# Filler matmuls between the groups of the tensor engine's walk, with a list of groups that skip them

A Trainium2 kernel in raw Bass, reviewed for correctness before it was run.

## The reference

~~~python
import numpy as np
import jax
import jax.numpy as jnp
def _softmax(x, axis=-1):
    return jax.nn.softmax(x, axis=axis)
def _gelu(x):
    return jax.nn.gelu(x, approximate=True)
def _silu(x):
    return jax.nn.silu(x)
def _sigmoid(x):
    return jax.nn.sigmoid(x)
def _layernorm(x, axis=-1, eps=1e-05):
    m = jnp.mean(x, axis=axis, keepdims=True)
    v = jnp.var(x, axis=axis, keepdims=True)
    return (x - m) / jnp.sqrt(v + eps)
def _scatter_add(tgt, idx, src, axis=0):
    return tgt.at[idx].add(src)
def _segment_sum(src, seg, n):
    return jax.ops.segment_sum(src, seg, n)
kernel_name = 'mk_gnn_preln_d1_gnn_r8_a946c1'
def setup_inputs(seed: int=0):
    np.random.seed(seed)
    _w = jnp.asarray
    def _rec_inputs():
        import jax
        import jax.numpy as jnp
        _gk = jax.random.key(seed)
        x = -0.0002117 + 1 * jax.random.normal(jax.random.fold_in(_gk, 1), (12500, 256), jnp.float32)
        _s = jax.random.randint(jax.random.fold_in(_gk, 2), (100000,), 0, 12500, jnp.int32)
        _d = jax.random.randint(jax.random.fold_in(_gk, 3), (100000,), 0, 12500, jnp.int32)
        _loop = jnp.arange(12500, dtype=jnp.int32)
        src = jnp.concatenate([_s, _d, _loop])
        dst = jnp.concatenate([_d, _s, _loop])
        _o = jnp.argsort(dst, stable=True)
        src = src[_o]
        dst = dst[_o]
        return (x, src, dst)
    x, src, dst = _rec_inputs()
    def _L0_gnn_setup():
        import jax, jax.numpy as jnp
        import numpy as np
        N = 12500
        E = 200000
        D = 256
        BN_EPS = 1e-05
        def _batchnorm(x, gamma, beta):
            mu = jnp.mean(x, axis=0)
            var = jnp.var(x, axis=0)
            return (x - mu) * jax.lax.rsqrt(var + BN_EPS) * gamma + beta
        def _gin_conv(x, src, dst, n, W1, b1, gamma, beta, W2, b2):
            agg = jax.ops.segment_sum(x[src], dst, num_segments=n)
            h = x + agg
            h = jax.nn.relu(_batchnorm(h @ W1 + b1, gamma, beta))
            return jax.nn.relu(h @ W2 + b2)
        key = jax.random.key(seed)
        ks = jax.random.split(key, 8)
        x = jax.random.normal(ks[0], (N, D), dtype=jnp.float32)
        edge_index = jax.random.randint(ks[1], (2, E), 0, N, dtype=jnp.int64)
        s = 0.02
        inp = {'x': x, 'edge_index': edge_index, 'g0': jnp.ones((D,), jnp.float32), 'b0': jnp.zeros((D,), jnp.float32), 'W1a': jax.random.normal(ks[2], (D, D), jnp.float32) * s, 'b1a': jnp.zeros((D,), jnp.float32), 'g1': jnp.ones((D,), jnp.float32), 'bt1': jnp.zeros((D,), jnp.float32), 'W1b': jax.random.normal(ks[3], (D, D), jnp.float32) * s, 'b1b': jnp.zeros((D,), jnp.float32), 'W2a': jax.random.normal(ks[4], (D, D), jnp.float32) * s, 'b2a': jnp.zeros((D,), jnp.float32), 'g2': jnp.ones((D,), jnp.float32), 'bt2': jnp.zeros((D,), jnp.float32), 'W2b': jax.random.normal(ks[5], (D, D), jnp.float32) * s, 'b2b': jnp.zeros((D,), jnp.float32)}
        return inp
    _L0_gnn_all = _L0_gnn_setup()
    _L0_gnn_in = {k: v for k, v in _L0_gnn_all.items() if k in ('g0', 'b0', 'W1a', 'b1a', 'g1', 'bt1', 'W1b', 'b1b', 'W2a', 'b2a', 'g2', 'bt2', 'W2b', 'b2b')}
    del _L0_gnn_all
    return {'x': x, 'src': src, 'dst': dst, 'L0_gnn_g0': _L0_gnn_in['g0'], 'L0_gnn_b0': _L0_gnn_in['b0'], 'L0_gnn_W1a': _L0_gnn_in['W1a'], 'L0_gnn_b1a': _L0_gnn_in['b1a'], 'L0_gnn_g1': _L0_gnn_in['g1'], 'L0_gnn_bt1': _L0_gnn_in['bt1'], 'L0_gnn_W1b': _L0_gnn_in['W1b'], 'L0_gnn_b1b': _L0_gnn_in['b1b'], 'L0_gnn_W2a': _L0_gnn_in['W2a'], 'L0_gnn_b2a': _L0_gnn_in['b2a'], 'L0_gnn_g2': _L0_gnn_in['g2'], 'L0_gnn_bt2': _L0_gnn_in['bt2'], 'L0_gnn_W2b': _L0_gnn_in['W2b'], 'L0_gnn_b2b': _L0_gnn_in['b2b']}
def reference(x, src, dst, L0_gnn_g0, L0_gnn_b0, L0_gnn_W1a, L0_gnn_b1a, L0_gnn_g1, L0_gnn_bt1, L0_gnn_W1b, L0_gnn_b1b, L0_gnn_W2a, L0_gnn_b2a, L0_gnn_g2, L0_gnn_bt2, L0_gnn_W2b, L0_gnn_b2b):
    import jax
    import jax.numpy as jnp
    def _L0_gnn_ref(x, edge_index, g0, b0, W1a, b1a, g1, bt1, W1b, b1b, W2a, b2a, g2, bt2, W2b, b2b):
        import jax, jax.numpy as jnp
        import numpy as np
        N = 12500
        E = 200000
        D = 256
        BN_EPS = 1e-05
        def _batchnorm(x, gamma, beta):
            mu = jnp.mean(x, axis=0)
            var = jnp.var(x, axis=0)
            return (x - mu) * jax.lax.rsqrt(var + BN_EPS) * gamma + beta
        def _gin_conv(x, src, dst, n, W1, b1, gamma, beta, W2, b2):
            agg = jax.ops.segment_sum(x[src], dst, num_segments=n)
            h = x + agg
            h = jax.nn.relu(_batchnorm(h @ W1 + b1, gamma, beta))
            return jax.nn.relu(h @ W2 + b2)
        n = x.shape[0]
        src, dst = (edge_index[0], edge_index[1])
        h = _batchnorm(x, g0, b0)
        h = _gin_conv(h, src, dst, n, W1a, b1a, g1, bt1, W1b, b1b)
        h = jax.nn.relu(h)
        h = _gin_conv(h, src, dst, n, W2a, b2a, g2, bt2, W2b, b2b)
        return jax.nn.relu(h)
    edge_index = jnp.stack([src, dst])
    h = jnp.maximum(_layernorm(x, axis=-1), 0.0)
    x = x + _L0_gnn_ref(h, edge_index, L0_gnn_g0, L0_gnn_b0, L0_gnn_W1a, L0_gnn_b1a, L0_gnn_g1, L0_gnn_bt1, L0_gnn_W1b, L0_gnn_b1b, L0_gnn_W2a, L0_gnn_b2a, L0_gnn_g2, L0_gnn_bt2, L0_gnn_W2b, L0_gnn_b2b)
    return x
_drawn_inputs = setup_inputs
def setup_inputs(seed=0):
    import zlib
    import numpy as np
    out = dict(_drawn_inputs(seed))
    spreads = {'L0_gnn_g0': (1.0, 0.2),
     'L0_gnn_b0': (0.0, 0.636),
     'L0_gnn_b1a': (0.0, 2.0),
     'L0_gnn_g1': (1.0, 0.536),
     'L0_gnn_bt1': (0.0, 0.516),
     'L0_gnn_b1b': (0.0, 0.1),
     'L0_gnn_b2a': (0.0, 2.0),
     'L0_gnn_g2': (1.0, 0.2),
     'L0_gnn_bt2': (0.0, 0.532),
     'L0_gnn_b2b': (0.0, 0.1)}
    factors = {}
    for name, (base, spread) in spreads.items():
        noise = np.random.default_rng([zlib.crc32(name.encode()), seed]).standard_normal(out[name].shape)
        drawn = base * np.exp(spread * noise) if base else spread * noise
        out[name] = jnp.asarray(drawn.astype(out[name].dtype))
    for name, factor in factors.items():
        out[name] = (out[name] * factor).astype(out[name].dtype)
    return out
~~~

## The kernel before

This version passed the check below.

Parts that the change does not touch are left out, as marked.

~~~python
import math
from contextlib import ExitStack
import concourse.bass as bass
from concourse import mybir
P = 128
N = 12500
D = 256
E = 212500
KC = D // P
LN_EPS = 1e-5
BN_EPS = 1e-5
NB = (N + P - 1) // P
NPAD = NB * P
LAST = N - (NB - 1) * P
CH = 7
NCH = NB // CH
LB = NCH // 2
NPAIR = NB // 2
PB = 4
G = 8
GE = G * P
NG = (E + GE - 1) // GE
TAIL = E - (NG - 1) * GE
R = 4
RW = 272
DP = 260
NALL = NG * NB
NC_G = (NG + P - 1) // P
FAR = 1.0e6
PLAIN = 24
FIRST = PLAIN * GE
STEP = 64
STRIDE = GE + STEP
REACH = 95
WIN = STRIDE + 2 * REACH
SHIFTS = 8
NGR = 197
NODES_PER_GROUP = GE * N / E
FIRST_NODE = FIRST * N / E
NODE_TOL = 32
BASE_MAX = float(N - 100)
LEAST = [max(STEP * (g - PLAIN) + FIRST_NODE - NODE_TOL - REACH, g * NODES_PER_GROUP - P) for g in range(NGR)]
MOST = [LEAST[g] + 2 * NODE_TOL + 2 ** SHIFTS for g in range(NGR)]
BLOCK_END = [max(g for g in range(NGR) if LEAST[g] < P * (b + 1)) for b in range(NB)]
BLOCKS_AFTER = [[b for b in range(NB) if BLOCK_END[b] == g] for g in range(NGR)]
BLOCKS_REACHED = [min(NB, int(MOST[g] // P) + 2) for g in range(NGR)]
SLOT = [g % R if g < NGR else R - 2 + (g - NGR) % 2 for g in range(NG)]
SLOT_BEFORE = [max([h for h in range(g) if SLOT[h] == SLOT[g]], default=None) for g in range(NG)]
QUADS = NGR // R
PREP_GROUPS = [(max(PLAIN, c * P), min(NGR, (c + 1) * P)) for c in range(NC_G)]
PREP_STAGES = SHIFTS + 8
PREP_AT = [{i + 2: i for i in range(PREP_STAGES)}, {2 * i + 40: i for i in range(PREP_STAGES)}]
assert NB % (2 * CH) == 0 and TAIL < GE and NG < NC_G * P
assert E - N + FIRST_NODE + NODE_TOL <= NGR * GE and STEP + 2 * REACH < 2 ** SHIFTS
assert len(BLOCKS_AFTER[NGR - 1]) == 2 and max(len(x) for x in BLOCKS_AFTER[:NGR - 1]) == 1
assert max(PREP_AT[0]) < PLAIN - R and max(PREP_AT[1]) < P - R
F32 = mybir.dt.float32
I32 = mybir.dt.int32
ALU = mybir.AluOpType
ACT = mybir.ActivationFunctionType
def build(nc, x, src, dst, g0, b0, W1a, b1a, g1, bt1, W1b, b1b, W2a, b2a, g2, bt2, W2b, b2b, out):
    tables = [nc.dram_tensor(f"node_rows_{i}", (NPAD, D), F32, kind="Internal").ap() for i in range(2)]
    layers = [(W1a, b1a, g1, bt1, W1b, b1b), (W2a, b2a, g2, bt2, W2b, b2b)]
    ctx = ExitStack()
    with ctx:
        def sb(name, shape, dt=F32):
            return ctx.enter_context(nc.sbuf_tensor(name, shape, dt))
        def pb(name, shape):
            return ctx.enter_context(nc.psum_tensor(name, shape, F32))
        def sem(name):
            return ctx.enter_context(nc.semaphore(name))
        acc = sb("acc", [P, (NB + 1) * DP])
        rows = sb("rows", [P, R * G * RW])
        def ring_rows(i, width):
            at = i * NC_G * (GE + 1)
            return rows[:, at:at + NC_G * width].rearrange("p (c e) -> p c e", e=width)
        dst_full = ring_rows(0, GE + 1)
        dst_given = dst_full[:, :, 0:GE]
        node_steps, src_rows, src_above = [ring_rows(i, GE) for i in range(1, 4)]
        edge_ints = sb("edge_ints", [P, NC_G * GE], I32)
        src_int = edge_ints[:, :].rearrange("p (c e) -> p c e", e=GE)
        src_all = edge_ints[:, 0:NG * G]
        window_ints = sb("window_ints", [P, NC_G * (GE + 1)], I32)
        dst_int = window_ints[:, :].rearrange("p (c e) -> p c e", e=GE + 1)
        dst_all = sb("dst_all", [P, NG * G])
        work = sb("work", [P, 2 * NC_G * GE])
        dst_rows = work[:, 0:NC_G * GE].rearrange("p (c e) -> p c e", e=GE)
        edge_tmp = work[:, NC_G * GE:2 * NC_G * GE].rearrange("p (c e) -> p c e", e=GE)
        node_major = work[:, 0:2 * D].rearrange("p (u f) -> p u f", f=D)
        scaled = work[:, 2 * D:4 * D].rearrange("p (u f) -> p u f", f=D)
        feat_major = work[:, 4 * D:(4 + CH) * D].rearrange("p (u k f) -> p u k f", k=KC, f=P)
        pre_relu = work[:, (4 + CH) * D:(6 + CH) * D].rearrange("p (u f) -> p u f", f=D)
        WIN_DST, WIN_TMP = 6 * D, 6 * D + WIN + 1
        work_ints = work[:, :].bitcast(I32)
        win_dst = work_ints[:, WIN_DST:WIN_DST + WIN + 1]
        win_tmp = work_ints[:, WIN_TMP:WIN_TMP + WIN]
        win_src = window_ints[:, 0:WIN]
        group_dst = work[:, WIN_DST:WIN_DST + GE]
        group_tmp = work[:, WIN_TMP:WIN_TMP + GE]
        group_src = window_ints[:, :].bitcast(F32)[:, 0:GE]
        onehot = sb("onehot", [P, 2, G, P])
        iota_row = sb("iota_row", [P, P])
        part_col = sb("part_col", [P, 1])
        ident = sb("ident", [P, P])
        ones = sb("ones", [P, P])
        block_start = sb("block_start", [P, NB])
        block_starts_next = sb("block_starts_next", [P, NB - 1])
        group_no = sb("group_no", [P, NC_G])
        first_block = sb("first_block", [P, NC_G])
        first_lane = sb("first_lane", [P, NC_G])
        first_node = sb("first_node", [P, 1], I32)
        first_node_col = sb("first_node_col", [P, 1])
        window_ends = sb("window_ends", [P, NC_G, 2], I32)
        ends_above = sb("ends_above", [P, NC_G, 2])
        node_line = sb("node_line", [P, 5, NC_G])
        window_base = sb("window_base", [P, NC_G])
        offset_col = sb("offset_col", [P, 3])
        regular = sb("regular", [P, 1])
        self_scale = sb("self_scale", [P, NB])
        self_tmp = sb("self_tmp", [P, NB])
        checks = sb("checks", [P, 8])
        check_sum = sb("check_sum", [P, 8])
        faults = sb("faults", [P, 1])
        keep = sb("keep", [P, 1])
        fold_from = sb("fold_from", [P, 1])
        group_base = sb("group_base", [P, NC_G])
        in_first = sb("in_first", [P, NG])
        in_second = sb("in_second", [P, NG])
        group_col = sb("group_col", [1, NG], I32)
        is_general = sb("is_general", [1, 1], I32)
        w_a = [sb(f"w_a{i}", [P, KC, D]) for i in range(2)]
        w_b = [sb(f"w_b{i}", [P, KC, D]) for i in range(2)]
        vec = sb("vec", [P, 8, KC])
        bias_b = [sb(f"bias_b{i}", [P, D]) for i in range(2)]
        ln_stats = sb("ln_stats", [P, CH, 6])
        ln_mv = sb("ln_mv", [P, LB, CH, 2])
        ln_var = sb("ln_var", [P, LB, CH])
        ln_root = sb("ln_root", [P, LB, CH])
        ln_half = sb("ln_half", [P, CH])
        ln_scale = sb("ln_scale", [P, LB, CH])
        ln_bias = sb("ln_bias", [P, LB, CH])
        bn_stats = sb("bn_stats", [P, KC, NB * 6])
        bn_mv = sb("bn_mv", [P, KC, 2])
# ... lines 144 to 154 left out
        mm_ps = [pb(f"mm_ps{i}", [P, 512]) for i in range(2)]
        set_ps = pb("set_ps", [P, 512])
        pair_ps = tr_ps + mm_ps
        x_loaded = [sem(f"x_loaded{i}") for i in range(LB)]
# ... lines 159 to 222 left out
        def x_slot(i):
            return rows[:, i * CH * D:(i + 1) * CH * D].rearrange("p (k f) -> p k f", f=D)
        def at(table, i):
            return table[0:1, bass.ds(i, 1)]
        def tile_of(slot, t, width):
            return rows[:, (slot * G + t) * RW:(slot * G + t) * RW + width]
        EDGE_PIECES = ((0, P), (P, 64), (P + 64, NG - 1 - P - 64), (NG - 1, 1))
        EDGE_DMAS = 2 * len(EDGE_PIECES) + 1 + 4
        LOW, REST, FULL = FIRST - REACH, P - PLAIN, NGR - 1 - P
        WINDOW_DMAS = (4, 4)
        CONST_DMAS = 6 + 8
        BN = 4
        POOL_LOADED = 4
        POOL_SETUP = 7
        SETUP_CHECKED = 19
        SETUP_LANES = SETUP_CHECKED + 3 + NC_G
        SETUP_FOLDED = SETUP_LANES + 4 + NC_G + 2
        PREP_ROUNDS = 5
        def landed(layer, g):
            before = layer * SLOT.count(SLOT[g]) + SLOT[0:g].count(SLOT[g])
            return (before + 1) * (16 * G)
        def edge_rows(of, at, step, n, width):
            return bass.AP(of.tensor, of.offset + at, [[step, n], [1, width]])
        block = ctx.enter_context(nc.Block())
        @block.sync
        def _(sp):
# ... lines 249 to 267 left out
            for i, (wa, _, _, _, wb, bb) in enumerate(layers):
                sp.dma_start(w_a[i][:, :, :], wa.rearrange("(k p) f -> p k f", p=P)).then_inc(consts_loaded, 16)
                sp.dma_start(w_b[i][:, :, :], wb.rearrange("(k p) f -> p k f", p=P)).then_inc(consts_loaded, 16)
                sp.dma_start(bias_b[i][:, :], bb.partition_broadcast(P)).then_inc(consts_loaded, 16)
            for i, v in enumerate((g0, b0, b1a, g1, bt1, b2a, g2, bt2)):
                sp.dma_start(vec[:, i, :], v.rearrange("(k p) -> p k", p=P),
                             allow_slow_non_contiguous=True).then_inc(consts_loaded, 16)
            sp.wait_ge(walk_ready, 1)
            for of, to, width in ((dst, win_dst, WIN + 1), (src, win_src, WIN)):
# ... lines 277 to 285 left out
            for c in range(NCH):
                store_rows(1, c, y_out, (c + 1) * CH)
            sp.wait_ge(groups_done, NG + NGR)
            def load_again(c):
                sp.dma_start(x_slot(c % 2), dram_chunk(x, c)).then_inc(x_again[c % 2], 16)
# ... lines 291 to 305 left out
        def _(pool):
# ... lines 307 to 310 left out
            pool.memset(block_of(NB - 1), 0.0).then_inc(pool_consts, 1)
            pool.iota(iota_row[:, :], [[1, P]], base=0, channel_multiplier=0, allow_small_or_imprecise_dtypes=True)
            pool.iota(part_col[:, :], [[1, 1]], base=0, channel_multiplier=1, allow_small_or_imprecise_dtypes=True)
            pool.iota(block_start[:, :], [[P, NB]], base=0, channel_multiplier=0, allow_small_or_imprecise_dtypes=True)
            pool.iota(group_no[:, :], [[P, NC_G]], base=0, channel_multiplier=1, allow_small_or_imprecise_dtypes=True)
            pool.memset(checks[:, :], 0.0)
            pool.memset(ones[:, :], 1.0)
# ... lines 318 to 322 left out
                done += 1
            pool.wait_ge(pool_consts, 2)
            setup(pool.tensor_scalar(ident[:, :], iota_row[:, :], part_col[:, 0:1], None, ALU.is_equal))
            setup(pool.tensor_scalar(block_starts_next[:, :], block_start[:, 0:NB - 1], float(P), None, ALU.add))
            pool.wait_ge(edges_loaded, 16 * EDGE_DMAS)
            setup(pool.tensor_copy(dst_full, dst_int[:, :, :]))
            setup(pool.tensor_copy(src_rows, src_int[:, :, :]))
            assert done == POOL_LOADED
            pool.wait_ge(pool_setup, done)
            setup(pool.tensor_tensor(node_steps, dst_given, dst_full[:, :, 1:GE + 1], ALU.subtract))
            setup(pool.tensor_tensor(src_above, src_rows, dst_given, ALU.subtract))
            pool.wait_ge(pool_setup, done)
            setup(pool.tensor_tensor(dst_rows, node_steps, node_steps, ALU.mult))
            assert done == POOL_SETUP
            pool.wait_ge(setup_done, SETUP_FOLDED - 2)
            pool.wait_ge(src_ready, 1)
            pool.memset(rows[:, :].rearrange("p (t w) -> p t w", w=RW)[:, :, D:D + 1], 1.0).then_inc(pool_consts, 1)
            pool.wait_ge(pool_consts, 3)
            def gather(layer):
                pool.wait_ge(table_stored, 16 * NCH * (layer + 1))
                for g in range(NG):
                    slot, before = SLOT[g], SLOT_BEFORE[g]
                    if layer == 0 and g in (PLAIN, P):
                        pool.wait_ge(src_plain, 1 if g == PLAIN else 2)
                    if before is not None:
                        pool.wait_ge(groups_done, layer * NG + before + 1)
                        if before >= NGR:
                            pool.wait_ge(slot_landed[slot], landed(layer, before))
                    elif layer and slot >= R - 2:
                        pool.wait_ge(slot_landed[slot], landed(0, max(h for h in range(NG) if SLOT[h] == slot)))
                    for j in range(G):
                        pool.indirect_dma_start(
                            tile_of(slot, j, D), None, tables[layer][:, :],
                            bass.IndirectOffsetOnAxis(src_all[:, g * G + j:g * G + j + 1], 0)
                        ).then_inc(slot_landed[slot], 16)
            gather(0)
            gather(1)
            for slot in range(R - 2, R):
                pool.wait_ge(slot_landed[slot], landed(1, max(h for h in range(NG) if SLOT[h] == slot)))
        @block.tensor
        def _(pe):
            pe.sem_inc(y_done, CH)
            pe.sem_inc(sum_transposed, 2)
            pe.wait_ge(pool_setup, POOL_LOADED)
            def tiles_to_columns(rows_of):
                for c in range(NC_G):
                    for j in range(G):
                        bank = pair_ps[c * (G // 4) + j // 4]
                        mm = pe.transpose(bank[:, (j % 4) * P:(j % 4 + 1) * P], rows_of[:, c, j * P:(j + 1) * P], ident[:, :])
                return mm
            tiles_to_columns(src_rows).then_inc(src_transposed, 1)
            pe.wait_ge(setup_done, SETUP_CHECKED)
            pe.matmul(agg_ps[1][:, 0:8], ones[:, :], checks[:, :], start=True, stop=True).then_inc(setup_products, 1)
            pe.wait_ge(setup_done, SETUP_LANES)
            for c in range(NC_G):
                pe.matmul(agg_ps[0][:, c * P:(c + 1) * P], ones[:, :], diag[:, 0, c, :], start=(c == 0), stop=False,
                          skip_group_check=True)
            for c in range(NC_G):
                mm = pe.matmul(agg_ps[0][0:1, D + c * P:D + (c + 1) * P], first_block[:, c:c + 1], ident[:, :],
                               start=False, stop=(c == NC_G - 1), skip_group_check=True)
            mm.then_inc(setup_products, 1)
            pe.matmul(lane_ps[:, 0:P], ones[:, :], diag[:, 1, 0, :], start=True, stop=True).then_inc(setup_products, 1)
            pe.wait_ge(setup_done, SETUP_FOLDED)
            pe.wait_ge(src_ready, 1)
            tiles_to_columns(dst_rows).then_inc(setup_products, 1)
            def transpose_pair(q):
                pe.wait_ge(h_ready, (2 * q + 1) // CH + 1)
                if q >= PB:
                    pe.wait_ge(pair_measured, q - PB + 1)
                for u in range(2):
                    for k in range(KC):
                        at_col = (k * 2 + u) * P
                        mm = pe.transpose(pair_ps[q % PB][:, at_col:at_col + P], half_block(2 * q + u, k), ident[:, :])
                mm.then_inc(transposed, 1)
            def affine_to_rows():
                pe.wait_ge(bn_step, BN + 1)
                for v in range(2):
                    for k in range(KC):
                        mm = pe.matmul(set_ps[:, (v * KC + k) * P:(v * KC + k + 1) * P], ones[:, :], diag[:, v, k, :],
                                       start=(v + k == 0), stop=(v + k == KC), skip_group_check=True)
                mm.then_inc(setup_products, 1)
            def walk(layer):
                width = D + 1 if layer == 0 else D
                def sum_group(g):
                    pe.wait_ge(onehot_ready, layer * NGR + g + 1)
                    pe.wait_ge(slot_landed[g % R], landed(layer, g))
                    for t in range(G):
                        mm = pe.matmul(agg_ps[g % 2][:, 0:width], onehot[:, g % 2, t, :], tile_of(g % R, t, width),
                                       start=(t == 0), stop=(t == G - 1))
                    mm.then_inc(groups_done, 1)
                def prep_product(c, i):
                    pe.wait_ge(prep_ready, c * (PREP_ROUNDS + 1) + i + 1)
                    if i == 0:
                        pe.matmul(set_ps[:, 0:P], ones[:, :], diag[:, 0, c, :], start=True, stop=False, skip_group_check=True)
                        mm = pe.matmul(set_ps[0:1, P:2 * P], first_block[:, c:c + 1], ident[:, :], start=False, stop=True,
                                       skip_group_check=True)
                    else:
                        of = group_dst if i < 3 else group_src
                        for j in range(4):
                            first = ((i - 1) % 2 * 4 + j) * P
                            mm = pe.transpose(set_ps[:, j * P:(j + 1) * P], of[:, first:first + P], ident[:, :])
                    mm.then_inc(prep_products, 1)
                def transpose_sum(b, par):
                    pe.wait_ge(sum_taken, b + (layer * NB + 1))
                    for k in range(KC):
                        of = node_major[:, par, k * P:(k + 1) * P] if layer == 0 else half_block(b, k)
                        mm = pe.transpose(tr_ps[par][:, k * P:(k + 1) * P], of, ident[:, :])
                    mm.then_inc(sum_transposed, 1)
                def first_product(b, par):
                    pe.wait_ge(sum_taken, b + (layer * NB + 3))
                    pe.wait_ge(z_kept, b + (layer * NB + 1))
                    for o in range(KC):
                        for k in range(KC):
                            mm = pe.matmul(mm_ps[par][:, o * P:(o + 1) * P], w_a[layer][:, k, o * P:(o + 1) * P],
                                           feat_major[:, par, k, :], start=(o == 0 and k == 0),
                                           stop=(o == KC - 1 and k == KC - 1), skip_group_check=True)
                    mm.then_inc(z_done, 1)
                def sum_complete(b):
                    if layer == 0:
                        pe.wait_ge(sum_ready, b + 1)
                    else:
                        pe.wait_ge(sums_added, 2 * (layer * NGR + BLOCK_END[b] + 1))
                with pe.If(pe.value_load(is_general[0:1, 0:1], min_val=0, max_val=1) == 0):
                    for g in range(NGR + 2):
                        if g < NGR:
                            sum_group(g)
                        for c in range(NC_G if layer == 0 else 0):
                            i = PREP_AT[c].get(g, 0) - (PREP_STAGES - PREP_ROUNDS)
                            if i >= 0:
                                prep_product(c, i)
                        for b in BLOCKS_AFTER[g - 2] if g >= 2 else []:
                            first_product(b, b % 2)
                        for b in BLOCKS_AFTER[g - 1] if 1 <= g <= NGR else []:
                            sum_complete(b)
                            transpose_sum(b, b % 2)
                    pe.sem_inc(groups_done, NG - NGR)
                with pe.If(pe.value_load(is_general[0:1, 0:1], min_val=0, max_val=1) == 1):
                    def sum_pair(n, slot, j, count):
                        pe.wait_ge(pairs_added, n + 1)
                        pe.wait_ge(pairs_placed, n + 1)
                        pe.wait_ge(slot_landed[slot], count)
                        for t in range(G):
                            mm = pe.matmul(agg_ps[j][:, 0:width], onehot[:, j, t, :], tile_of(slot, t, width),
                                           start=(t == 0), stop=(t == G - 1))
                        mm.then_inc(pairs_done, 1)
                    with pe.Fori(0, QUADS) as q:
                        for slot in range(R):
                            with pe.Fori(0, NB // 2) as i:
                                for j in range(2):
                                    sum_pair(q * (R * NB) + i * 2 + (layer * NALL + slot * NB + j), slot, j,
                                             q * (16 * G) + landed(layer, slot))
                            pe.wait_ge(pairs_done, q * (R * NB) + (layer * NALL + (slot + 1) * NB))
                            pe.sem_inc(groups_done, 1)
                    for g in range(QUADS * R, NG):
                        with pe.Fori(0, NB // 2) as i:
                            for j in range(2):
                                sum_pair(i * 2 + (layer * NALL + g * NB + j), SLOT[g], j, landed(layer, g))
                        pe.wait_ge(pairs_done, layer * NALL + (g + 1) * NB)
                        pe.sem_inc(groups_done, 1)
                    pe.wait_ge(pairs_added, (layer + 1) * NALL + 2)
                    for b in range(NB):
                        if layer == 0:
                            pe.wait_ge(sum_ready, b + 1)
                        transpose_sum(b, b % 2)
                        first_product(b, b % 2)
            def second_product(layer):
                for b in range(NB):
                    m = layer * NB + b
                    pe.wait_ge(act_ready, m + 1)
                    pe.wait_ge(y_biased, m + 1)
                    for k in range(KC):
                        mm = pe.matmul(mm_ps[b % 2][:, 0:D], feat_major[:, b % CH, k, :], w_b[layer][:, k, :],
                                       start=(k == 0), stop=(k == KC - 1))
                    mm.then_inc(y_done, 1)
            pe.wait_ge(walk_ready, 1)
            for q in range(NPAIR):
                transpose_pair(q)
            pe.wait_ge(consts_loaded, 16 * CONST_DMAS)
            affine_to_rows()
            for layer in range(2):
                walk(layer)
                second_product(layer)
        @block.scalar
        def _(act):
            act.wait_ge(pool_consts, 1)
            act.dma_start(first_node[:, :], dst[FIRST:FIRST + 1].partition_broadcast(P)).then_inc(edges_loaded, 16)
            def ends_of(at, step, n, apart, count):
                return bass.AP(dst.tensor, dst.offset + at, [[step, n], [apart, count]])
            at_row = LOW + REST * STRIDE
            for to, of in ((window_ends[0:PLAIN, 0, :], ends_of(0, GE, PLAIN, GE - 1, 2)),
                           (window_ends[PLAIN:P, 0, :], ends_of(LOW, STRIDE, REST, WIN - 1, 2)),
                           (window_ends[0:FULL, 1, :], ends_of(at_row, STRIDE, FULL, WIN - 1, 2)),
                           (window_ends[FULL:FULL + 1, 1, 0:1], ends_of(at_row + FULL * STRIDE, STRIDE, 1, 1, 1))):
                act.dma_start(to, of, allow_slow_non_contiguous=True).then_inc(edges_loaded, 16)
            act.sem_inc(z_kept, 2)
            act.sem_inc(sum_taken, 2)
            def ln_root_of(i, k):
                act.wait_ge(ln_measured, i * LB + (k + 1))
                act.activation(ln_root[:, k, :], ln_var[:, k, :], ACT.Sqrt).then_inc(ln_rooted, 1)
            def normalize(i, k):
                act.wait_ge(ln_ready, i * LB + (k + 1))
                for u in range(CH):
                    b = i * (LB * CH) + (k * CH + u)
                    ins = act.activation(block_of(b), block_of(b), ACT.Relu,
                                         bias=ln_bias[:, k, u:u + 1], scale=ln_scale[:, k, u:u + 1])
                ins.then_inc(h_ready, 1)
            for i in range(2):
                for k in range(LB):
                    ln_root_of(i, k)
                    if k:
                        normalize(i, k - 1)
                normalize(i, LB - 1)
            def bn_root_of(which):
                act.wait_ge(bn_step, which * BN + (which > 0) + 2)
                act.activation(bn_root[:, :], bn_var[:, :], ACT.Sqrt).then_inc(bn_rooted, 1)
            act.wait_ge(src_transposed, 1)
            for c in range(NC_G):
                n = min(P, NG - c * P)
                to = src_all[:, c * P * G:(c * P + n) * G].rearrange("p (g j) -> p j g", j=G)
                for h in range(G // 4):
# ... lines 543 to 583 left out
        def _(dve):
# ... lines 585 to 598 left out
            def ln_measure(i, k):
                dve.wait_ge(x_loaded[k], i * (32 if k == LB - 1 else 16) + 16)
                for u in range(CH):
                    ins = dve.bn_stats(ln_stats[:, u, :], block_of(i * (LB * CH) + (k * CH + u)))
                    if k and u >= 1:
                        ln_finish(i, k - 1, u - 1)
                ins.then_inc(ln_step, 1)
# ... lines 606 to 638 left out
            setup(dve.tensor_scalar(offset_col[:, 1:2], first_node[:, :], -FIRST_NODE, None, ALU.add))
            setup(dve.tensor_scalar(node_line[:, 0, :], group_no[:, :], float(NG - 1), NODES_PER_GROUP, ALU.min, ALU.mult))
            dve.wait_ge(setup_done, done)
            setup(dve.scalar_tensor_tensor(edge_tmp[:, :, :], src_above, 0.0, node_steps, ALU.is_equal, ALU.mult))
# ... lines 643 to 648 left out
            dve.wait_ge(setup_done, done)
            setup(dve.scalar_tensor_tensor(window_base[:, :], node_line[:, 2, :], BASE_MAX, node_line[:, 1, :], ALU.min, ALU.max))
            setup(dve.tensor_scalar(checks[:, 7:8], offset_col[:, 2:3], float(NODE_TOL * NODE_TOL), None, ALU.is_gt))
            dve.wait_ge(setup_done, done)
# ... lines 653 to 655 left out
            setup(dve.tensor_scalar(checks[:, 1:3], ends_above[:, :, 0], 0.0, None, ALU.is_lt))
            setup(dve.tensor_scalar(checks[:, 3:5], ends_above[:, :, 1], float(2 ** SHIFTS - 1), None, ALU.is_gt))
            setup(dve.tensor_tensor(node_line[:, 3, :], ends_above[:, :, 1], ends_above[:, :, 0], ALU.subtract))
            dve.wait_ge(setup_done, done)
# ... lines 660 to 666 left out
            for c in range(NC_G):
                setup(dve.tensor_scalar(diag[:, 0, c, :], ident[:, :], first_lane[:, c:c + 1], None, ALU.mult))
            assert done == SETUP_LANES
            dve.tensor_scalar(is_general[:, :], faults[0:1, :], 0.5, None, ALU.is_gt)
# ... lines 671 to 692 left out
            for c in range(NC_G):
                n = min(P, NG - c * P)
                to = dst_all[:, c * P * G:(c * P + n) * G].rearrange("p (g j) -> p j g", j=G)
                for h in range(G // 4):
# ... lines 697 to 726 left out
            def affine_rows_of_h():
# ... lines 728 to 730 left out
                for v, column in enumerate((bn_scale, bn_shift)):
                    for k in range(KC):
                        ins = dve.tensor_scalar(diag[:, v, k, :], ident[:, :], column[:, k:k + 1], None, ALU.mult)
                ins.then_inc(bn_step, 1)
                dve.wait_ge(setup_products, 5)
                dve.tensor_copy(affine_rows[:, :, :].rearrange("p v f -> p (v f)"), set_ps[:, :]).then_inc(setup_done, 1)
                dve.wait_ge(setup_done, done + 1)
            def place(layer, g):
# ... lines 739 to 743 left out
            def prep(c, stage):
# ... lines 745 to 752 left out
                def tiles_from_columns(to, h):
                    of = set_ps[:, :].rearrange("p (j g) -> p j g", g=P)[:, :, lanes]
                    return dve.tensor_copy(to[:, lo * G:hi * G].rearrange("p (g j) -> p j g", j=G)[:, h * 4:h * 4 + 4, :], of)
                if stage == 0:
                    dve.wait_ge(windows_loaded, 16 * sum(WINDOW_DMAS[0:c + 1]))
                    step(dve.tensor_scalar(win_tmp, win_dst[:, 0:WIN], window_base[:, c:c + 1], None, ALU.subtract))
                    after()
                    step(dve.scalar_tensor_tensor(win_src, win_src, float(2 ** SHIFTS), win_tmp, ALU.mult, ALU.add))
                    after()
                    step(dve.tensor_tensor(win_tmp, win_dst[:, 0:WIN], win_dst[:, 1:WIN + 1], ALU.is_equal))
                    after()
                    step(dve.tensor_tensor(win_src, win_src, win_tmp, ALU.mult))
                elif stage <= SHIFTS:
                    bit = stage - 1
                    by = 2 ** bit
# ... lines 768 to 775 left out
                    step(dve.tensor_tensor(kept[:, 0:WIN - by], kept[:, 0:WIN - by], moved[:, by:WIN], ALU.bitwise_or))
                elif stage == SHIFTS + 1:
                    tmp = win_tmp[:, 0:GE]
                    after()
                    step(dve.tensor_scalar(tmp, win_src[:, 0:GE], 2 ** SHIFTS - 1, None, ALU.bitwise_and))
                    after()
                    step(dve.tensor_scalar(group_dst, tmp, window_base[:, c:c + 1], None, ALU.add))
                    after()
                    step(dve.tensor_scalar(tmp, win_src[:, 0:GE], SHIFTS, None, ALU.logical_shift_right))
                    after()
                    step(dve.tensor_copy(group_src, tmp))
                elif stage == SHIFTS + 2:
                    after()
                    step(dve.tensor_scalar(group_tmp[:, 0:NB - 1], block_starts_next[:, :], group_dst[:, 0:1], 0.0,
# ... lines 790 to 794 left out
                    after()
                    step(dve.tensor_scalar(diag[:, 0, c, :], ident[:, :], first_lane[:, c:c + 1], None, ALU.mult))
                    step(dve.tensor_scalar(group_dst, group_dst, group_base[:, c:c + 1], None, ALU.subtract))
                    after()
# ... lines 799 to 801 left out
                else:
                    i = stage - (SHIFTS + 3)
                    dve.wait_ge(prep_products, c * PREP_ROUNDS + i + 1)
                    if i == 0:
                        dve.tensor_scalar(in_second[:, lo:hi], set_ps[:, lanes], part_col[:, 0:1], None, ALU.is_gt)
                        dve.tensor_scalar(in_first[:, lo:hi], set_ps[:, lanes], part_col[:, 0:1], None, ALU.is_le)
                        ins = dve.tensor_scalar(group_col[:, lo:hi], set_ps[0:1, P + lanes.start:P + lanes.stop], float(DP), None,
                                                ALU.mult)
                    elif i < 3:
# ... lines 811 to 824 left out
            def walk(layer):
                width = D + 1 if layer == 0 else D
                def add_group(g):
                    col = dve.value_load(at(group_col, g), min_val=0, max_val=(NB - 1) * DP)
                    dve.wait_ge(groups_done, layer * NG + g + 1)
                    dve.wait_ge(sums_added, 2 * (layer * NGR + g))
                    dve.wait_ge(self_added, layer * NB + BLOCKS_REACHED[g])
                    for of, lanes in ((col, in_first), (col + DP, in_second)):
# ... lines 833 to 844 left out
                with dve.If(dve.value_load(is_general[0:1, 0:1], min_val=0, max_val=1) == 0):
                    for g in range(NGR + 4):
                        if g < NGR:
                            add_group(g)
                            if g + 2 < NGR:
                                place(layer, g + 2)
                            for c in range(NC_G if layer == 0 else 0):
                                if g in PREP_AT[c]:
                                    prep(c, PREP_AT[c][g])
                            if layer == 0:
                                for b in BLOCKS_AFTER[g]:
# ... lines 856 to 890 left out
            def dense(layer):
                dve.wait_ge(z_measured, layer + 1)
                scale_and_shift(layer + 1, vec[:, 3 + 3 * layer, :], vec[:, 4 + 3 * layer, :])
                for b in range(NB):
                    par, c, u = b % 2, b // CH, b % CH
                    if layer == 1 and u == 0:
                        dve.wait_ge(x_again[c % 2], 16 * (c // 2 + 1 + (c == NCH - 1)))
                    dve.wait_ge(y_done, layer * NB + b + 1 + CH)
                    dve.tensor_tensor(pre_relu[:, par, :], mm_ps[par][:, 0:D], bias_b[layer][:, :], ALU.add
                                      ).then_inc(y_biased, 1)
                    dve.wait_ge(y_biased, layer * NB + b + 3)
                    if layer == 0:
                        dve.tensor_scalar(block_of(b), pre_relu[:, par, :], 0.0, None, ALU.max).then_inc(y_out, 1)
                    else:
                        dve.scalar_tensor_tensor(block_of(b), pre_relu[:, par, :], 0.0, x_slot(c % 2)[:, u, :],
                                                 ALU.max, ALU.add).then_inc(y_out, 1)
            dve.wait_ge(walk_ready, 1)
            begin_walk(0)
# ... lines 909 to 916 left out
_INS = ["x", "src", "dst"] + [f"L0_gnn_{n}" for n in
                              ("g0", "b0", "W1a", "b1a", "g1", "bt1", "W1b", "b1b", "W2a", "b2a", "g2", "bt2", "W2b", "b2b")]
def kernel(**inputs):
# ... lines 920 to 924 left out
    for name in _INS:
        a = np.ascontiguousarray(inputs[name])
        arrays[f"in_{name}"] = a
        aps.append(nc.dram_tensor(f"in_{name}", a.shape, mybir.dt.from_np(a.dtype), kind="ExternalInput").ap())
    out = nc.dram_tensor("out_0", (N, D), F32, kind="ExternalOutput").ap()
# ... lines 930 to 933 left out
~~~

## The change

The tensor engine idles between groups while it waits for gathered rows and one-hot tiles, so its clock gate falls back to the low rate. The change issues `FILL` = 24 matmuls of no consequence after each group's sum, so that the array stays busy and the useful matmuls run at the full clock. The fillers write the spare bank `set_ps` and read only constants. `SET_TAKEN` lists the layer-0 groups in which the preparation rounds own that bank, and those groups skip the filler.

~~~diff
--- before.py
+++ after.py
@@ -49,8 +49,10 @@
 QUADS = NGR // R
 PREP_GROUPS = [(max(PLAIN, c * P), min(NGR, (c + 1) * P)) for c in range(NC_G)]
 PREP_STAGES = SHIFTS + 8
 PREP_AT = [{i + 2: i for i in range(PREP_STAGES)}, {2 * i + 40: i for i in range(PREP_STAGES)}]
+SET_TAKEN = [g for at in PREP_AT for g in range(min(h for h in at if at[h] > SHIFTS + 2), max(at) + 2)]
+FILL = 24
 assert NB % (2 * CH) == 0 and TAIL < GE and NG < NC_G * P
 assert E - N + FIRST_NODE + NODE_TOL <= NGR * GE and STEP + 2 * REACH < 2 ** SHIFTS
 assert len(BLOCKS_AFTER[NGR - 1]) == 2 and max(len(x) for x in BLOCKS_AFTER[:NGR - 1]) == 1
 assert max(PREP_AT[0]) < PLAIN - R and max(PREP_AT[1]) < P - R
@@ -409,8 +411,11 @@
                     for t in range(G):
                         mm = pe.matmul(agg_ps[g % 2][:, 0:width], onehot[:, g % 2, t, :], tile_of(g % R, t, width),
                                        start=(t == 0), stop=(t == G - 1))
                     mm.then_inc(groups_done, 1)
+                def keep_clock():
+                    for _ in range(FILL):
+                        pe.matmul(set_ps[:, 0:D], ident[:, :], bias_b[layer][:, :], start=True, stop=True)
                 def prep_product(c, i):
                     pe.wait_ge(prep_ready, c * (PREP_ROUNDS + 1) + i + 1)
                     if i == 0:
                         pe.matmul(set_ps[:, 0:P], ones[:, :], diag[:, 0, c, :], start=True, stop=False, skip_group_check=True)
@@ -445,8 +450,10 @@
                 with pe.If(pe.value_load(is_general[0:1, 0:1], min_val=0, max_val=1) == 0):
                     for g in range(NGR + 2):
                         if g < NGR:
                             sum_group(g)
+                        if g < NGR - 1 and not (layer == 0 and g in SET_TAKEN):
+                            keep_clock()
                         for c in range(NC_G if layer == 0 else 0):
                             i = PREP_AT[c].get(g, 0) - (PREP_STAGES - PREP_ROUNDS)
                             if i >= 0:
                                 prep_product(c, i)
~~~

## The check

The check is the build for the chip, then a run in the instruction-level simulator with its race detector on. The run must end, and the outputs must be finite and agree with the reference within bounds. The ways it can end:

A. it passes
B. a data race: two accesses to the same memory (SBUF, PSUM or DRAM) that nothing orders, a PSUM bank conflict among them
C. a semaphore race: a wait that different increments can meet, or an increment or clear that is not ordered with a wait and can change what the wait sees
D. deadlock or hang: instructions wait on each other for ever, whether the build finds the cycle, the simulator stops, or the run times out
E. NaN or inf turns up in an output or on the way
F. wrong values: finite, but they differ from the reference by more than the check allows
G. a read of memory that was never written or still holds another tile's data, or an access out of bounds
H. the build refuses the kernel: no space, an operand or instruction that the hardware rules do not allow, or a check of the builder such as low-precision accumulation
I. the chip stops the program with an error

## The review, before the run

**Filler operands.** `ident` and `bias_b[layer]` are ready: the PE passes `pe.wait_ge(pool_setup, POOL_LOADED)` and `pe.wait_ge(consts_loaded, 16 * CONST_DMAS)` before `affine_to_rows()`, and nothing shown rewrites them later. The shapes fit: 128x128 stationary, 256 fp32 columns, half a bank. `start=True, stop=True` leaves no group open. No semaphore is incremented, so every existing count stands. Filler results are never consumed, so wrong values need a filler to land before a real reader.

**Writers and readers of `set_ps`.** The PE writes it in `affine_to_rows`, `prep_product` and now `keep_clock`. PE-to-PE order is program order. The DVE reads it in `affine_rows_of_h` and in `prep` stages 11 to 15. Each DVE read must finish before the next filler. The fillers wait on nothing themselves, so that order has to come from the PE's other waits, such as those in `sum_group`, `prep_product` and the block products. The PSUM page says a PE write against a VectorE read in the same bank and quadrant is a collision that hardware does not arbitrate.

**Into a preparation window.** `PREP_AT[0]` puts stages 11..15 at g = 13..17, so `SET_TAKEN` holds 13..18. `PREP_AT[1]` puts them at 62..70, so it holds 62..71. A filler at 12 or 61 precedes the next `prep_product` on the same engine. Within a window each `prep_product` waits for `prep_ready`. This side is safe.

**Out of a preparation window.** The last read for c = 0 is stage 15 in DVE trip 17. The first filler afterwards is at PE g = 19.
- `sum_group(19)` waits for `onehot_ready` >= 20, which `place(0, 19)` supplies.
- The DVE trip runs `add_group(g)`, then `place(layer, g + 2)`, then `prep(...)`. `place(0, 19)` is therefore in trip 17 and ahead of the `set_ps` read.
- `slot_landed` follows the gather, which waits for `groups_done` from the PE.
- The block waits do not help. `BLOCK_END` is 14, 16, 19 for b = 5, 6, 7, so `sum_ready` for block 6 comes from trip 16, and block 7 comes later.
- The sixth `prep_ready` increment of c = 0 has no PE waiter before c = 1.

Nothing orders that read before the filler. The same holds for c = 1: the read is in trip 70, the filler is at 72, and `place(0, 72)` is also in trip 70 before `prep`. `BLOCKS_AFTER[70]` is empty, and the wait for block 33 comes after the filler at 72. The list ends one group early: 20 and 73 would be the first covered by `onehot_ready`.

**Entry of layer 0.** `affine_to_rows` increments `setup_products`. The DVE then copies all 512 columns with `dve.tensor_copy(affine_rows..., set_ps[:, :])` and signals only `setup_done`, which the PE does not wait on again. The PE goes straight to `sum_group(0)` and then the g = 0 filler. The loop places only g + 2, so places 0 and 1 come earlier, most likely in `begin_walk(0)`, ahead of the affine copy. If so, `onehot_ready` >= 1 says nothing about the copy. The layer-0 gather waits for stored rows and setup semaphores, not for the affine rows. This is probably the first unordered pair. `begin_walk` is not shown, but the g = 19 case does not depend on it.

**Timing.** Eight fp32 products of 257 columns usually precede a filler, so the DVE read will normally be over and the values correct. That is no ordering, and a detector that follows semaphores will object. Only a detector that demands overlap in time would let it through.

**Layer 1.** No `set_ps` reader is shown there, so those fillers look safe. Layer 0's last preparation read is long past.

**Build and hang.** No new allocation, no new wait, legal matmul operands. The extra 24 matmuls per group cost time but cannot block.

The least trusted place is the boundary between `keep_clock()` and the DVE's reads of `set_ps`: at g = 0, and at the upper end of each `SET_TAKEN` range.

A 0.17, B 0.76, C 0.01, D 0.01, E 0.005, F 0.02, G 0.005, H 0.015, I 0.005

Forecast: B

## The result

The version failed with a data race.

~~~text
PsumBankConflict: PSUM bank conflict (core 0): DVE READ(set_ps) and the earlier PE WRITE(set_ps) both use PSUM bank 7, partitions 0-31, and nothing orders them: the earlier instruction is PE instruction #247 and engine DVE is only synchronized with PE instructions through #238. Two engines may not access one 2048-byte PSUM bank within the same 32-partition quadrant at the same time, reads included and whether or not their bytes overlap (here partitions 0-127 on PE and 0-127 on DVE): the bank is one single-ported RAM per partition and the hardware does not arbitrate. On trn2 the NEFF runs to completion and NRT reports TRAINIUM_NC_ERROR_TYPE_PSUM_COLLISION (NRT_EXEC_COMPLETED_WITH_ERR, code 1004), a colliding read can return corrupted data and a colliding Activation or DVE write is mostly dropped; measured for every pairing of a PE write, an Activation read or write and a DVE read or write in one block, clean across quadrants and across banks. Order the two with a semaphore wait, or put them on different banks. (neuron-cc's scheduler fences such pairs, in a pass concourse does not run; Tile serializes the accesses to each PSUM bank.)
Prior Instruction I-11021 :  PE Matmult out=[dt.float32@set_ps_set:[[512, 128], [1, 256]]] in=[dt.float32@bias_b0_set:[[256, 128], [1, 256]], dt.float32@ident_set:[[128, 128], [1, 128]]] start_tensor_calc=True stop_tensor_calc=True tile_size=(128, 128) tile_position=(0, 0) 
Current Instruction I-32615 : DVE TensorCopy wait:S[setup_products]>=5 out=[dt.float32@affine_rows_set:[[512, 128], [1, 512]]] in=[dt.float32@set_ps_set:[[512, 128], [1, 512]]]  update:S[setup_done]++1
~~~

## The repair

A later version passed the same check. Against the failing version:

~~~diff
--- before.py
+++ after.py
@@ -44,19 +44,19 @@
 BLOCK_END = [max(g for g in range(NGR) if LEAST[g] < P * (b + 1)) for b in range(NB)]
 BLOCKS_AFTER = [[b for b in range(NB) if BLOCK_END[b] == g] for g in range(NGR)]
 BLOCKS_REACHED = [min(NB, int(MOST[g] // P) + 2) for g in range(NGR)]
 SLOT = [g % R if g < NGR else R - 2 + (g - NGR) % 2 for g in range(NG)]
 SLOT_BEFORE = [max([h for h in range(g) if SLOT[h] == SLOT[g]], default=None) for g in range(NG)]
 QUADS = NGR // R
 PREP_GROUPS = [(max(PLAIN, c * P), min(NGR, (c + 1) * P)) for c in range(NC_G)]
 PREP_STAGES = SHIFTS + 8
 PREP_AT = [{i + 2: i for i in range(PREP_STAGES)}, {2 * i + 40: i for i in range(PREP_STAGES)}]
-SET_TAKEN = [g for at in PREP_AT for g in range(min(h for h in at if at[h] > SHIFTS + 2), max(at) + 2)]
+SET_TAKEN = [0, 1] + [g for at in PREP_AT for g in range(min(h for h in at if at[h] > SHIFTS + 2), max(at) + 3)]
 FILL = 24
 assert NB % (2 * CH) == 0 and TAIL < GE and NG < NC_G * P
 assert E - N + FIRST_NODE + NODE_TOL <= NGR * GE and STEP + 2 * REACH < 2 ** SHIFTS
 assert len(BLOCKS_AFTER[NGR - 1]) == 2 and max(len(x) for x in BLOCKS_AFTER[:NGR - 1]) == 1
 assert max(PREP_AT[0]) < PLAIN - R and max(PREP_AT[1]) < P - R
 F32 = mybir.dt.float32
 I32 = mybir.dt.int32
 ALU = mybir.AluOpType
 ACT = mybir.ActivationFunctionType
~~~

## Why

**The fault.** `keep_clock()` writes `set_ps[:, 0:D]` from the PE and waits on nothing of its own. In layer 0 the guard `not (layer == 0 and g in SET_TAKEN)` left g = 0 open. The DVE was then not yet known to have finished its copy out of the same bank:

`dve.wait_ge(setup_products, 5)`
`dve.tensor_copy(affine_rows[:, :, :].rearrange("p v f -> p (v f)"), set_ps[:, :]).then_inc(setup_done, 1)`

The copy signals `setup_done`, and the PE has no later wait on that semaphore. The wait on `setup_products` orders the copy after the affine products. Nothing orders the filler after the copy.

**The tool's numbers.** N = 12500 gives NB = 98 and NPAIR = 49, and E = 212500 gives NC_G = 2. PE matmuls and transposes in code order:
- `tiles_to_columns(src_rows)`: 16.
- The checks product: 1. The lane products: 2 + 2. The `lane_ps` product: 1.
- `tiles_to_columns(dst_rows)`: 16, total 38.
- 49 pairs of 4 transposes: 196, total 234.
- `affine_to_rows`: 4, total 238.

#238 is thus the last affine product. It makes the fifth increment of `setup_products`, and the message says DVE is synchronized through #238. #239 to #246 are the eight products of `sum_group(0)`, and #247 is the first filler of trip g = 0. Its operands, `ident` and `bias_b0`, match the report.

The tool lists the filler as the earlier access. So `onehot_ready` >= 1 was reached without waiting for the copy. The DVE loop calls only `place(layer, g + 2)`, so groups 0 and 1 must be placed before that loop. The placing lines are left out; `begin_walk(0)` is the likely site.

**The repair.** The repair makes two edits to `SET_TAKEN`, and both act through an existing wait.
- `[0, 1] +` moves the first layer-0 filler to g = 2. `sum_group(2)` waits for `onehot_ready` >= 3, supplied by `place(0, 2)` in DVE trip 0. With the affine copy ahead of the walk in DVE order, that wait carries the copy to the PE. This removes the reported conflict. If group 1 is also placed ahead of the copy, as is likely, it needs skipping for the same reason as group 0.
- `max(at) + 3` makes the preparation ranges 13 to 19 and 62 to 72. The next fillers are at 20 and 73. They follow `place(0, 20)` in trip 18 and `place(0, 73)` in trip 71, after the last `set_ps` reads in trips 17 and 70.

These are real orderings. They do not merely silence the check: with the affine copy ahead of the walk, each layer-0 filler now runs behind a semaphore value that the DVE reaches after its latest earlier read of the bank. `FILL`, the filler's operands and the layer-1 fillers have no part in the fault, and the repair leaves them alone.

**Not settled.** The run stopped at the first conflict, so the conflicts expected at g = 19 and g = 72 were never reported. A version with only `[0, 1]` added was not run, nor one with only `[0]`. By the lines shown nothing orders those later reads, but several DVE and ACT lines are left out.

## On a chip

It can do harm on a chip. The Trainium skill's page "PSUM — Partial Sum Buffer" says a TensorE write and a VectorE read on one bank and quadrant at once raise `PSUM_COLLISION`, end with status 1004 and can give the reader wrong data. By the code, a filler that lands before the copy also overwrites columns 0 to 255, which hold the scale rows (v = 0); whether either happens depends on timing that no chip run above shows.

## The review in hindsight

The forecast was right, and "Entry of layer 0" names the exact pair that the tool reports. The deciding step was to follow the DVE copy's completion to `setup_done` and note that the PE "does not wait on again". Together with the observation that the loop places only g + 2, it made it likely that `onehot_ready` >= 1 says nothing about the copy.

One claim was too easy: "the DVE read will normally be over and the values correct." At g = 0 the tool lists the filler as the earlier access and the copy as the current one. The code already hinted at this. `sum_group(0)` needs only an early `onehot_ready` value and a landed slot, and nothing shown makes either depend on the copy. A filler that comes first replaces the scale rows, so wrong values were a more serious consequence than the review allowed.

The review leaned on g = 19 as the firm case. The run never got that far. The repair widens that range too, which agrees with the review's observation that "The list ends one group early". No run isolates it.

## What to carry to other kernels

When filler work is added that writes a borrowed PSUM bank, list every reader of that bank on another engine, including one-off reads before the loop, and find the wait by which the writer learns that each read is over. For a skip list by trip number, check that by the first unskipped filler the writer has waited on a semaphore value that cannot be reached before the read has finished. When one engine works a few trips ahead, count which of its trips supplies that value. Discarding the filler's result does not make its write harmless.
